# A change to a kernel

A Trainium2 kernel in raw Bass. Each change is traced through the code before it is run; then its result is given, and at the end why.

## The inputs

The reference program's inputs, by name, type and shape:

~~~text
dense_ctx: float32 [512, 16]
ids: int32 [512, 64]
tbl_0: float32 [1000, 16]
tbl_1: float32 [1250, 16]
tbl_2: float32 [125000, 16]
tbl_3: float32 [12500, 16]
tbl_4: float32 [1250, 16]
tbl_5: float32 [1250, 16]
tbl_6: float32 [1250, 16]
tbl_7: float32 [12500, 16]
tbl_8: float32 [125000, 16]
tbl_9: float32 [1000, 16]
tbl_10: float32 [12500, 16]
tbl_11: float32 [1250, 16]
tbl_12: float32 [12500, 16]
tbl_13: float32 [12500, 16]
tbl_14: float32 [125000, 16]
tbl_15: float32 [125000, 16]
tbl_16: float32 [12500, 16]
tbl_17: float32 [1250, 16]
tbl_18: float32 [125000, 16]
tbl_19: float32 [1250, 16]
tbl_20: float32 [1250, 16]
tbl_21: float32 [1000, 16]
tbl_22: float32 [12500, 16]
tbl_23: float32 [125000, 16]
tbl_24: float32 [1250, 16]
tbl_25: float32 [1000, 16]
tbl_26: float32 [12500, 16]
tbl_27: float32 [1000, 16]
tbl_28: float32 [12500, 16]
tbl_29: float32 [12500, 16]
tbl_30: float32 [125000, 16]
tbl_31: float32 [1000, 16]
tbl_32: float32 [12500, 16]
tbl_33: float32 [125000, 16]
tbl_34: float32 [12500, 16]
tbl_35: float32 [1250, 16]
tbl_36: float32 [125000, 16]
tbl_37: float32 [1250, 16]
tbl_38: float32 [12500, 16]
tbl_39: float32 [1000, 16]
tbl_40: float32 [12500, 16]
tbl_41: float32 [1250, 16]
tbl_42: float32 [1000, 16]
tbl_43: float32 [125000, 16]
tbl_44: float32 [125000, 16]
tbl_45: float32 [1000, 16]
tbl_46: float32 [125000, 16]
tbl_47: float32 [1250, 16]
tbl_48: float32 [1250, 16]
tbl_49: float32 [1000, 16]
tbl_50: float32 [1000, 16]
tbl_51: float32 [125000, 16]
tbl_52: float32 [1250, 16]
tbl_53: float32 [1000, 16]
tbl_54: float32 [1000, 16]
tbl_55: float32 [1250, 16]
tbl_56: float32 [125000, 16]
tbl_57: float32 [1000, 16]
tbl_58: float32 [1000, 16]
tbl_59: float32 [1000, 16]
tbl_60: float32 [1000, 16]
tbl_61: float32 [1000, 16]
tbl_62: float32 [1250, 16]
tbl_63: float32 [1250, 16]
W_top1: float32 [400, 512]
b_top1: float32 [512]
W_top2: float32 [512, 256]
b_top2: float32 [256]
W_top3: float32 [256, 1]
L0_rec_W0: float32 [4096, 128]
L0_rec_W1: float32 [8192, 128]
L0_rec_W2: float32 [8192, 128]
~~~

## The kernel

This version passes the check below. Parts that the changes do not touch are left out, as marked.

~~~python
from contextlib import ExitStack
import concourse.bass as bass
from concourse import mybir
F32 = mybir.dt.float32
F32R = mybir.dt.float32r
I32 = mybir.dt.int32
U32 = mybir.dt.uint32
ALU = mybir.AluOpType
ACT = mybir.ActivationFunctionType
AX_X = mybir.AxisListType.X
P = 128
FIELDS, DIM, BATCH = 64, 16, 512
NF = 128
CH = 512
SAMPLES = CH // DIM
CHUNKS = BATCH * DIM // CH
PER_BLOCK = P // SAMPLES
BLOCKS = CHUNKS // PER_BLOCK
XA, RB = 8, 16
N_X = FIELDS // XA
N_Y = FIELDS // RB
N_H = NF // RB
PAIR = 2
SUB = CH // P
SUB_B = P // DIM
HALF_B = SUB_B // 2
RING = 4
PROD = 4
HI = 3
RAW_AT = (3, 7)
LAG = 2
W2_I, W2_SLOTS = 4, 2
HIDDEN1, HIDDEN2, DENSE = 512, 256, 16
LAYER1_EARLY = 6
L1_A = [(1, c, a, c) for c in range(LAYER1_EARLY) for a in range(0, N_X, PAIR)]
L0 = [(0, c, a, c) for c in range(N_Y) for a in range(0, 2 * c + 2, PAIR)]
L0_MID = [(l, c, a, j + LAYER1_EARLY) for l, c, a, j in L0]
L1_B = [(1, c, a, c + N_Y) for c in range(LAYER1_EARLY, N_H) for a in range(0, N_X, PAIR)]
GROUPS = L1_A + L0_MID + L1_B
GROUPS_LAST = L1_A + [(1, c, a, c) for c in range(LAYER1_EARLY, N_H) for a in range(0, N_X, PAIR)]
N_G, N_R = len(GROUPS), N_Y + N_H
L0_END = len(L1_A) + len(L0)
W0_TILES = [(c, a) for c in range(N_Y) for a in range(2 * c + 2)]
KINDS = [("pool", "dve", "pool", "raw" if c in RAW_AT else "dve") for c in range(N_H)]
def kind_of(group):
    layer, c, a, _ = group
    return KINDS[c][a // PAIR] if layer else "raw"
def places(groups, *kinds):
    return [g for g, x in enumerate(groups) if kind_of(x) in kinds]
def split_places(groups):
    return places(groups, "pool", "dve")
N_SPLIT, N_POOL, N_DVE = (len(places(GROUPS, *k)) for k in (("pool", "dve"), ("pool",), ("dve",)))
W1_SPLIT = {(c, a + i): n for n, (c, a, i) in enumerate(
    (c, a, i) for c in range(N_H) for a in range(0, N_X, PAIR) if KINDS[c][a // PAIR] != "raw" for i in range(PAIR))}
W1_RAW = {(c, a + i): n for n, (c, a, i) in enumerate(
    (c, a, i) for c in range(N_H) for a in range(0, N_X, PAIR) if KINDS[c][a // PAIR] == "raw" for i in range(PAIR))}
XCOL_AT = 0
XT_AT = (1, 2, 3, 4)
H2T_AT = 6
G_AT = (9, 13)
F_LOADS = FIELDS // W2_I
F_AT = tuple(16 + 3 * k // 2 for k in range(F_LOADS))
X_LOADS_AT = 5
RHS_LEAD = 8
NEXT_H_AT = L0_END + 4
def first_of(groups, g):
    return g == 0 or groups[g - 1][3] != groups[g][3]
def first_place(groups, j):
    return next(g for g, x in enumerate(groups) if x[3] == j)
def groups_before(t, g):
    return t * N_G + (len(L0) + g)
def rhs_before(t, j):
    return t * N_R + (N_Y + j)
def prod_slot(q, g):
    return (len(L0) + N_G * (q + 1) + g) % PROD
assert PER_BLOCK * N_G % PROD == 0
def back(groups, start, g, depth, *kinds):
    here = places(groups, *kinds)
    ahead = L0 if start else GROUPS
    there = [x - len(ahead) for x in places(ahead, *kinds)]
    every = there + here
    at = every.index(g) - depth
    return every[at] if at >= 0 else None
def side_before(bt, q):
    if q < 0:
        return 4
    return bt * 21 + (5 + 4 * q + (4 if q > 2 else 0))
def build(nc, ins, out):
    with ExitStack() as ctx:
        def sb(name, shape, dt=F32):
            return ctx.enter_context(nc.sbuf_tensor(f"{name}_sb", shape, dt))
        def psum(name, shape):
            return ctx.enter_context(nc.psum_tensor(name, shape, F32))
        def sem(name):
            return ctx.enter_context(nc.semaphore(name))
        x_dram = nc.dram_tensor("x_scratch", [FIELDS, CHUNKS * CH], F32, kind="Internal").ap()
        h1_dram = nc.dram_tensor("h1_scratch", [NF, CHUNKS * CH], F32, kind="Internal").ap()
        ident = sb("ident", [P, P])
        mask = sb("mask", [P, HALF_B])
        w0 = sb("w0", [P, len(W0_TILES), NF])
        w1_raw = sb("w1_raw", [P, len(W1_RAW), NF])
        w1_hi = sb("w1_hi", [P, len(W1_SPLIT), NF], F32R)
        w1_lo = sb("w1_lo", [P, len(W1_SPLIT), NF], F32R)
        w2 = sb("w2", [P, W2_SLOTS, W2_I, NF])
        ids = sb("ids", [P, BLOCKS, FIELDS], I32)
        ids_now = sb("ids_now", [P, FIELDS], I32)
        rows = sb("rows", [P, FIELDS, DIM])
        xt = sb("xt", [FIELDS, P, DIM])
        x_tiles = sb("x_tiles", [P, 2, N_X, CH])
        rhs_ring = sb("rhs_ring", [P, RING, CH])
        hi = sb("hi", [P, HI, PAIR, CH], F32R)
# ... lines 112 to 122 left out
        w0_back = x_tiles[:, 1].rearrange("p a n -> p (a n)")[:, 0:len(W0_TILES) * NF]
        w1_whole = gsum[:].rearrange("p i b -> p (i b)")[:, 0:len(W1_SPLIT) * NF]
        w1_hi_flat = w1_hi[:].rearrange("p k n -> p (k n)")
        w1_lo_flat = w1_lo[:].rearrange("p k n -> p (k n)")
# ... lines 127 to 139 left out
        side = psum("side", [P, 2, CH])
        ids_loaded = sem("ids_loaded")
        consts_loaded = sem("consts_loaded")
        w0_loaded = sem("w0_loaded")
        w0_summed = sem("w0_summed")
        w1_loaded = sem("w1_loaded")
        w1_hi_ready = sem("w1_hi_ready")
        w1_lo_ready = sem("w1_lo_ready")
        w2_loaded = [sem(f"w2_loaded{k}") for k in range(W2_SLOTS)]
        w2_free = sem("w2_free")
        top_loaded = sem("top_loaded")
        ids_copied = sem("ids_copied")
        rows_gathered = sem("rows_gathered")
        x_stored = sem("x_stored")
        x_loaded = [sem(f"x_loaded{k}") for k in range(2)]
        rhs_loaded = [sem(f"rhs_loaded{k}") for k in range(RING)]
        rhs_ready = sem("rhs_ready")
        prod_ready = sem("prod_ready")
# ... lines 158 to 164 left out
        side_filled = sem("side_filled")
        side_copied = sem("side_copied")
# ... lines 167 to 171 left out
        pe_passed = sem("pe_passed")
        pool_passed = sem("pool_passed")
        block = ctx.enter_context(nc.Block())
        def each_chunk(eng, chunk):
            chunk(0, -1, 0)
            with eng.Fori(0, BLOCKS - 1) as bt:
                for q in range(PER_BLOCK):
                    chunk(bt, q, bt * PER_BLOCK + (q + 1))
            for q in range(PER_BLOCK - 1):
                chunk(BLOCKS - 1, q, (BLOCKS - 1) * PER_BLOCK + q + 1)
        def is_last(t):
            return isinstance(t, int) and t == CHUNKS - 1
        def groups_of(t):
            return GROUPS_LAST if is_last(t) else GROUPS
        def makes_xt(bt, q):
            return q == 2 and not (isinstance(bt, int) and bt == BLOCKS - 1)
        def wait_lo(eng, kind, t, index):
            if kind == "pool":
                eng.wait_ge(lo_pool_ready, t * N_POOL + (index + 1))
            else:
                eng.wait_ge(lo_dve_ready, t * N_DVE + (index + 1))
        @block.sync
        def _(sp):
            def load_x(t, par):
                cols = bass.ds(t * CH, CH)
                for a in range(N_X):
                    src = x_dram[a * XA:(a + 1) * XA, cols].unsqueeze(1).to_broadcast([XA, RB, CH])
                    sp.dma_start(x_tiles[:, par, a, :], src).then_inc(x_loaded[par], 16)
            def load_rhs(slot, src):
                rep = src.unsqueeze(0).to_broadcast([XA, RB, CH])
                sp.dma_start(rhs_ring[:, slot, :], rep).then_inc(rhs_loaded[slot], 16)
            sp.dma_start(ids[:], ins["ids"].rearrange("(t p) f -> p t f", p=P)).then_inc(ids_loaded, 16)
            sp.dma_start(ident[:], ins["identity"]).then_inc(consts_loaded, 16)
            sp.dma_start(mask[:], ins["sample_mask"]).then_inc(consts_loaded, 16)
            sp.dma_start(w0[:], ins["w0_tiles"][0]).then_inc(w0_loaded, 16)
            sp.dma_start(w0_back, ins["w0_tiles"][1].rearrange("p t n -> p (t n)")).then_inc(w0_loaded, 16)
            sp.dma_start(w1_whole, ins["w1_split"]).then_inc(w1_loaded, 16)
            sp.dma_start(w1_raw[:], ins["w1_raw"]).then_inc(w1_loaded, 16)
            sp.wait_ge(x_stored, 16)
            load_x(0, 0)
            for c in range(N_Y):
                load_rhs(c % RING, x_dram[c * RB:(c + 1) * RB, 0:CH])
            def w2_load(bt, k):
                sp.wait_ge(w2_free, bt * F_LOADS + (k + 1))
                sp.dma_start(w2[:, k % W2_SLOTS], ins["w2_rows"][:, k * W2_I:(k + 1) * W2_I, :]).then_inc(
                    w2_loaded[k % W2_SLOTS], 16)
            def load_place(q, t, j, last=False):
                if not (q < 0 and N_Y + j < RING):
                    sp.wait_ge(rhs_ready, rhs_before(t, j - (RING - 1)))
                layer, c = next((x[0], x[1]) for x in (GROUPS_LAST if last else GROUPS) if x[3] == j)
                source, cols = (h1_dram, bass.ds(t * CH, CH)) if layer else (x_dram, bass.ds(t * CH + CH, CH))
                load_rhs((N_Y + j) % RING, source[c * RB:(c + 1) * RB, cols])
            def first_places(t, q):
                sp.wait_ge(h1_stored, t * 16 + 16)
                for j in range(2):
                    load_place(q, t, j)
            first_places(0, -1)
            def chunk(bt, q, t):
                last = is_last(t)
                w2_done = 0
                for g in range(len(groups_of(t))):
                    if g == X_LOADS_AT:
                        sp.wait_ge(prod_ready, groups_before(t, 0))
                        if q < 0:
                            sp.wait_ge(w0_summed, 1)
                        if q == 2 and not last:
                            sp.wait_ge(x_stored, bt * 16 + 32)
                        if not last:
                            load_x(t + 1, q % 2)
                        else:
                            for dst, src in (
                                (wt1[:, 0:3, :], ins["W_top1"][0:3 * P, :].rearrange("(k p) n -> p k n", p=P)),
                                (wt1[0:DENSE, 3, :], ins["W_top1"][3 * P:3 * P + DENSE, :]),
                                (wt2, ins["W_top2"].rearrange("(k p) n -> p k n", p=P)),
                                (wt3, ins["w_top3_cols"]), (bt1, ins["b_top1_cols"]),
                                (bt2, ins["b_top2_cols"]), (dense, ins["dense_rows"]),
                            ):
                                sp.dma_start(dst, src).then_inc(top_loaded, 16)
                    for j in range(2, N_H if last else N_R):
                        if g == max(first_place(groups_of(t), j) - RHS_LEAD, 0):
                            load_place(q, t, j, last)
                    while q == 3 and w2_done < F_LOADS and F_AT[max(w2_done - W2_SLOTS, 0)] < g:
                        w2_load(bt, w2_done)
                        w2_done += 1
                    if g == NEXT_H_AT and not last:
                        first_places(t + 1, (q + 1) % PER_BLOCK)
                for k in range(w2_done, F_LOADS if q == 3 else 0):
                    w2_load(bt, k)
            each_chunk(sp, chunk)
            for k in range(F_LOADS):
                w2_load(BLOCKS - 1, k)
            sp.wait_ge(hid_copied, 7)
            sp.dma_start(out.rearrange("b o -> o b"), y).then_inc(y_stored, 16)
            sp.wait_ge(y_stored, 16)
        @block.gpsimd
        def _(pool):
            def gather(bt, part):
                if part == 0:
                    if not isinstance(bt, int) or bt > 0:
                        pool.wait_ge(rows_gathered, bt * (16 * FIELDS))
                    pool.tensor_copy(ids_now[:], ids[:, bass.ds(bt, 1), :].rearrange("p o f -> p (o f)")).then_inc(ids_copied, 1)
                    pool.wait_ge(ids_copied, bt + 1)
                    pool.sem_inc(pool_passed, 1)
                for f in range(part * FIELDS // 4, (part + 1) * FIELDS // 4):
                    pool.indirect_dma_start(
                        rows[:, f, :], None, ins[f"tbl_{f}"],
                        bass.IndirectOffsetOnAxis(ap=ids_now[:, f:f + 1].bitcast(U32), axis=0),
                    ).then_inc(rows_gathered, 16)
            def diagonal(bt, q, half):
                for s in range(2 * half, 2 * half + 2):
                    src = xcol[:, q % 2, s, :].unsqueeze(1).to_broadcast([P, HALF_B, FIELDS])
                    on = mask[:].unsqueeze(2).to_broadcast([P, HALF_B, FIELDS])
                    pool.tensor_tensor(xdiag[:, s % 2], src, on, ALU.mult).then_inc(xdiag_ready, 1)
            def chunk(bt, q, t, to_gather=None):
                groups = groups_of(t)
                before = side_before(bt, q)
                g_uses = before + (6 if makes_xt(bt, q) else 2)
                for g, x in enumerate(groups):
                    if g == 0 and q >= 0:
                        pool.wait_ge(side_copied, before)
                        diagonal(bt, q, 0)
                    if g == G_AT[0] + 1 and q >= 0:
                        pool.wait_ge(side_filled, g_uses + 1)
                        diagonal(bt, q, 1)
                    if g == len(L1_A) and to_gather:
                        if to_gather[1] == 0:
                            pool.wait_ge(side_copied, before + 5)
                        gather(*to_gather)
                    if kind_of(x) == "pool":
                        subtract(groups, q, t, g)
            def subtract(groups, q, t, g):
                e, slot = split_places(groups).index(g), prod_slot(q, g)
                pool.wait_ge(hi_ready, t * N_SPLIT + (e + 1))
                pool.tensor_tensor(lo[:, slot], prod[:, slot], hi[:, e % HI].bitcast(F32),
                                   ALU.subtract).then_inc(lo_pool_ready, 1)
            pool.wait_ge(ids_loaded, 16)
            for part in range(4):
                gather(0, part)
            pool.wait_ge(consts_loaded, 32)
            pool.wait_ge(side_copied, 4)
            gather(1, 0)
            chunk(0, -1, 0, (1, 1))
            chunk(0, 0, 1, (1, 2))
            chunk(0, 1, 2, (1, 3))
            with pool.Fori(0, BLOCKS - 2) as bt:
                for part in range(4):
                    here = (bt, part + 2) if part < 2 else (bt + 1, part - 2)
                    chunk(*here, bt * PER_BLOCK + (3 + part), (bt + 2, part))
            for t in range(PER_BLOCK * (BLOCKS - 2) + 3, CHUNKS):
                chunk((t - 1) // PER_BLOCK, (t - 1) % PER_BLOCK, t)
            pool.wait_ge(side_copied, side_before(BLOCKS - 1, 2) + 4)
            diagonal(BLOCKS - 1, 3, 0)
            pool.wait_ge(side_filled, side_before(BLOCKS - 1, 2) + 4 + 2)
            diagonal(BLOCKS - 1, 3, 1)
        @block.vector
        def _(dve):
            dve.wait_ge(w0_loaded, 32)
            w0_flat = w0[:].rearrange("p t n -> p (t n)")
            dve.tensor_tensor(w0_flat, w0_flat, w0_back, ALU.add).then_inc(w0_summed, 1)
            dve.wait_ge(w1_hi_ready, 1)
            dve.tensor_tensor(w1_lo_flat, w1_whole, w1_hi_flat.bitcast(F32), ALU.subtract).then_inc(w1_lo_ready, 1)
            def operands(par, a, bank):
                return x_tiles[:, par, a:a + PAIR, :], rhs[:, bank:bank + 1, :].to_broadcast([P, PAIR, CH])
            def sum_over_d(layer, src, t):
                dve.tensor_reduce(
                    z[:, layer, bass.ds(t * SAMPLES, SAMPLES)], src[:].rearrange("p (b d) -> p b d", d=DIM),
                    AX_X, ALU.add).then_inc(z_summed, 1)
            for g, (_, c, a, j) in enumerate(L0):
                if first_of(L0, g):
                    dve.wait_ge(rhs_ready, j + 1)
                if g == 0:
                    dve.wait_ge(x_loaded[0], 16 * N_X)
                if g >= PROD:
                    dve.wait_ge(prod_used, g - (PROD - 1))
                dve.tensor_tensor(prod[:, g % PROD], *operands(0, a, j % 2), ALU.mult).then_inc(prod_ready, 1)
            dve.wait_ge(h1_copied, 1)
            sum_over_d(0, h1, 0)
            def product(groups, bt, q, t, g):
                layer, c, a, j = groups[g]
                kind = kind_of(groups[g])
                if first_of(groups, g):
                    dve.wait_ge(rhs_ready, rhs_before(t, j) + 1)
                if layer == 0 and g == len(L1_A):
                    dve.wait_ge(x_loaded[q % 2], 16 * N_X if q < 0 else bt * (32 * N_X) + 16 * N_X * (2 + q // 2))
                par = (q + 1) % 2 if layer else q % 2
                if kind == "dve":
                    d = places(groups, "dve").index(g)
                    if q >= 0 or d > 0:
                        dve.wait_ge(lo_dve_ready, t * N_DVE + d)
                    dve.tensor_tensor(prod_ps[:], *operands(par, a, j % 2), ALU.mult).then_inc(prod_ready, 1)
                    return
                wait_slot(t, g)
# ... lines 364 to 366 left out
            def subtract(groups, q, t, g):
                e = split_places(groups).index(g)
                dve.wait_ge(hi_ready, t * N_SPLIT + (e + 1))
                wait_slot(t, g)
                dve.tensor_tensor(lo[:, prod_slot(q, g)], prod_ps[:], hi[:, e % HI].bitcast(F32),
                                  ALU.subtract).then_inc(lo_dve_ready, 1)
            def chunk(bt, q, t):
                last = is_last(t)
                groups = groups_of(t)
                for g in range(len(groups)):
                    if g == 8 and q >= 0:
                        dve.wait_ge(h2_copied, t)
                        sum_over_d(1, h2, t - 1)
                    if g == L0_END + 3 and not last:
                        dve.wait_ge(h1_copied, t + 2)
                        sum_over_d(0, h1, t + 1)
                    product(groups, bt, q, t, g)
                    if g > 0 and kind_of(groups[g - 1]) == "dve":
                        subtract(groups, q, t, g - 1)
# ... lines 386 to 389 left out
        def _(act):
            def copy_rhs(slot, bank, loads, free):
                act.wait_ge(rhs_loaded[slot], loads)
                if free is not None:
                    act.wait_ge(prod_ready, free)
                act.activation(rhs[:, bank, :], rhs_ring[:, slot, :], ACT.Copy).then_inc(rhs_ready, 1)
            def copy_xt(k, before):
                act.wait_ge(side_filled, before + 1)
                dst = xt[:, :, 4 * k:4 * k + 4].rearrange("f b d -> f d b")
                act.activation(dst, side[0:FIELDS, 0, :].rearrange("f (d b) -> f d b", d=4), ACT.Copy).then_inc(side_copied, 1)
            def store_xt(bt, before):
                act.wait_ge(side_copied, before)
                act.dma_start(x_dram[:, bass.ds(bt * (P * DIM), P * DIM)], xt[:].rearrange("f b d -> f (b d)")).then_inc(x_stored, 16)
            def copy_h1(t, bank):
                first = isinstance(t, int) and t == 0
                act.wait_ge(prod_used, len(L0) if first else groups_before(t, L0_END - N_G))
                if not first:
                    act.wait_ge(h1_stored, t * 16)
                    act.wait_ge(z_summed, 1 if isinstance(t, int) and t == 1 else t * 2 - 2)
                act.activation(h1[:], acc[:, bank, :], ACT.Copy).then_inc(h1_copied, 1)
                act.wait_ge(h1_copied, t + 1)
                act.dma_start(h1_dram[:, bass.ds(t * CH, CH)], h1[:]).then_inc(h1_stored, 16)
# ... lines 412 to 414 left out
            def copy_h2t(before):
                act.wait_ge(side_filled, before + 1)
                act.activation(h2t[:].rearrange("p s n -> p (s n)"), side[:, 0, :], ACT.Copy).then_inc(side_copied, 1)
# ... lines 418 to 429 left out
            def round_hi(groups, q, t, g):
# ... lines 431 to 437 left out
                else:
                    src = prod[:, prod_slot(q, g)]
                act.activation(hi[:, e % HI], src, ACT.Copy).then_inc(hi_ready, 1)
            act.wait_ge(w1_loaded, 32)
            act.activation(w1_hi_flat, w1_whole, ACT.Copy).then_inc(w1_hi_ready, 1)
            for k in range(4):
                copy_xt(k, k)
            store_xt(0, 4)
            for c in range(N_Y):
                copy_rhs(c % RING, c % 2, 16, None if c < 2 else sum(1 for x in L0 if x[3] <= c - 2))
            copy_h1(0, 0)
            def chunk(bt, q, t):
                last = is_last(t)
                groups = groups_of(t)
                before = side_before(bt, q)
                def copy(j):
                    if j < 2:
                        done = -(N_X // PAIR) if j == 0 else 0
                    else:
                        done = sum(1 for x in groups if x[3] <= j - 2)
                    slot = (N_Y + j) % RING
                    loads = t * (16 * N_R // RING) + 16 * ((N_Y + j) // RING + 1)
                    copy_rhs(slot, j % 2, loads, groups_before(t, done))
                def side_work(g, before):
                    if g == XCOL_AT:
                        if q >= 0:
                            copy_h2(t - 1, q % 2)
                        act.wait_ge(side_filled, before + 1)
                        act.activation(xcol[:, (q + 1) % 2], side[:, 0, 0:SUB * FIELDS].rearrange("p (s f) -> p s f", s=SUB),
                                       ACT.Copy).then_inc(side_copied, 1)
                        before = before + 1
                    if g in XT_AT and makes_xt(bt, q):
                        if g == XT_AT[0]:
                            act.wait_ge(x_stored, bt * 16 + 16)
                        copy_xt(XT_AT.index(g), before)
                        before = before + 1
                        if g == XT_AT[-1]:
                            store_xt(bt + 1, before)
                    if q >= 0 and g == H2T_AT:
                        copy_h2t(before)
                        before = before + 1
                    if q >= 0 and g in G_AT:
                        copy_g(q, G_AT.index(g), before)
                        before = before + 1
                    if g == L0_END and not last:
                        copy_h1(t + 1, q % 2)
                    return before
                for g in range(len(groups)):
                    j = groups[g][3]
                    if first_of(groups, g):
                        if j == 0:
                            copy(0)
                        if j + 1 <= groups[-1][3]:
                            copy(j + 1)
                    if kind_of(groups[g]) != "raw":
                        round_hi(groups, q, t, g)
                    if g >= LAG:
                        before = side_work(g - LAG, before)
                for g in range(len(groups) - LAG, len(groups)):
                    before = side_work(g, before)
                if q == 3:
                    copy_z3(bt, before)
# ... lines 500 to 513 left out
            act.wait_ge(hid_done, 7)
            act.activation(y, side[0:1, 0, :], ACT.Copy).then_inc(hid_copied, 1)
        @block.tensor
        def _(pe):
            def side_free(before):
                pe.wait_ge(side_copied, before)
                pe.sem_inc(pe_passed, 1)
            def turn_xt(k, bt, before):
                if k == 0:
                    pe.wait_ge(rows_gathered, bt * (16 * FIELDS) + 16 * FIELDS)
                    pe.sem_inc(pe_passed, 1)
                if not isinstance(before, int) or before > 0:
                    side_free(before)
                for d in range(4):
                    last = pe.transpose(side[0:FIELDS, 0, d * P:(d + 1) * P], rows[:, :, 4 * k + d], ident[:])
                last.then_inc(side_filled, 1)
            def layer0(g, n, slot, bank):
                _, c, a, _ = L0[g]
                pe.wait_ge(prod_ready, n + 1)
                for i in range(PAIR):
                    mm = pe.matmul(acc[:, bank, :], w0[:, W0_TILES.index((c, a + i)), :], prod[:, slot, i, :],
                                   start=g == 0 and i == 0, stop=g == len(L0) - 1 and i == PAIR - 1,
                                   skip_group_check=True)
                mm.then_inc(prod_used, 1)
# ... lines 538 to 578 left out
            def contract_w2(bt, k, before):
                if k == 0:
                    pe.wait_ge(side_copied, before)
                pe.wait_ge(w2_loaded[k % W2_SLOTS], bt * (16 * F_LOADS // W2_SLOTS) + 16 * (k // W2_SLOTS + 1))
                for i in range(W2_I):
                    mm = pe.matmul(side[:, 0, 0:P], w2[:, k % W2_SLOTS, i, :], gsum[:, k * W2_I + i, :],
                                   start=k == 0 and i == 0, stop=k == F_LOADS - 1 and i == W2_I - 1,
                                   skip_group_check=True)
                mm.then_inc(w2_free, 1)
                if k == F_LOADS - 1:
                    pe.drain().then_inc(side_filled, 1)
            pe.sem_inc(w2_free, W2_SLOTS)
            pe.wait_ge(consts_loaded, 32)
            for k in range(4):
                turn_xt(k, 0, k)
            pe.wait_ge(w0_summed, 1)
            for g in range(len(L0)):
                layer0(g, g, g % PROD, 0)
            pe.wait_ge(w1_lo_ready, 1)
            def chunk(bt, q, t):
                groups = groups_of(t)
                before = side_before(bt, q)
                loads = 0
                for g, (layer, c, a, j) in enumerate(groups):
                    if g == 0:
                        pe.wait_ge(h1_copied, t + 1)
                    if g == XCOL_AT:
                        side_free(before)
                        for s in range(SUB):
                            xs = xt[:, (q + 1) % 4 * SAMPLES + s * SUB_B:(q + 1) % 4 * SAMPLES + (s + 1) * SUB_B, :]
                            mm = pe.transpose(side[:, 0, s * FIELDS:(s + 1) * FIELDS], xs.rearrange("f b d -> f (b d)"),
                                              ident[0:FIELDS, 0:FIELDS])
                        mm.then_inc(side_filled, 1)
                        before = before + 1
                    if g in XT_AT and makes_xt(bt, q):
                        turn_xt(XT_AT.index(g), bt + 1, before)
                        before = before + 1
                    if q >= 0 and g == H2T_AT:
                        pe.wait_ge(h2_copied, t)
                        turn_h2(before)
                        before = before + 1
                    if q >= 0 and g in G_AT:
                        form_g(bt, q, G_AT.index(g), before)
                        before = before + 1
                    if q == 3 and g in F_AT:
                        contract_w2(bt, loads, before)
                        loads += 1
                    if layer == 0:
                        layer0(g - len(L1_A), groups_before(t, g), prod_slot(q, g), q % 2)
                    else:
                        layer1(groups, q, t, g)
            each_chunk(pe, chunk)
            pe.wait_ge(h2_copied, CHUNKS)
            tail = side_before(BLOCKS - 1, 2) + 4
            turn_h2(tail)
# ... lines 634 to 656 left out
def kernel(**inputs):
    import numpy as np
    import concourse.bacc as bacc
    from concourse.bass_utils import run_bass_kernel_spmd
    f = {k: np.ascontiguousarray(np.asarray(v)) for k, v in inputs.items()}
    arrays = {f"tbl_{i}": f[f"tbl_{i}"] for i in range(FIELDS)}
    arrays["ids"] = f["ids"]
    for name in ("W_top1", "W_top2"):
        arrays[name] = f[name]
    pairs0 = f["L0_rec_W0"].reshape(FIELDS, FIELDS, NF)
# ... lines 667 to 672 left out
    arrays["w0_tiles"] = np.ascontiguousarray(np.stack([np.stack(there, 1), np.stack(back, 1)]))
    pairs1 = f["L0_rec_W1"].reshape(N_X, XA, N_H, RB, NF)
    w1_tiles = pairs1.transpose(1, 3, 2, 0, 4).reshape(P, N_H, N_X, NF)
    arrays["w1_split"] = np.ascontiguousarray(np.concatenate([w1_tiles[:, c, a] for c, a in W1_SPLIT], 1))
    arrays["w1_raw"] = np.ascontiguousarray(np.stack([w1_tiles[:, c, a] for c, a in W1_RAW], 1))
# ... lines 678 to 683 left out
    arrays["sample_mask"] = np.ascontiguousarray(np.tile(np.kron(np.eye(HALF_B), np.ones((DIM, 1))), (2, 1)).astype(np.float32))
    nc = bacc.Bacc("TRN2", target_bir_lowering=False, num_devices=1)
    ins = {k: nc.dram_tensor(k, a.shape, mybir.dt.from_np(a.dtype), kind="ExternalInput").ap() for k, a in arrays.items()}
    out = nc.dram_tensor("out", (BATCH, 1), F32, kind="ExternalOutput").ap()
# ... lines 688 to 691 left out
~~~

## The check

Each version is built for the chip and then run in the instruction-level simulator with its race detector on. The run must end, and the outputs must be finite and agree with the reference within bounds. A version can fail by a data race, a semaphore race, a deadlock, NaN or inf, wrong values, a read of memory that it has not written, or a refusal by the build. The simulator fills memory that was never written with NaN and refuses most reads of bytes that still belong to an earlier tile. The race detector takes semaphore waits and drains, with what follows from them, as order. Queue order serves between TensorE's matmuls and transposes, except in the row-tile case below; on another engine it does not order a compute instruction's write after an earlier compute instruction's read, whatever the distance. It also counts as data races, when nothing orders them, two engines on one PSUM bank and 32-partition quadrant, reads included; two matmuls from different row tiles of one tiling mode into one bank and quadrant; and two Pool instructions in which different Q7 cores both read or both write the same 16 partitions, the cores being counted from each operand's start partition. A wait on an engine's compute instruction covers its earlier compute instructions. Most reads of SBUF or PSUM bytes last written under another tensor's name are refused, padding included.

## Change 1, to the kernel above

~~~diff
--- before.py
+++ after.py
@@ -25,22 +25,28 @@
 SUB_B = P // DIM
 HALF_B = SUB_B // 2
 RING = 4
-PROD = 4
+PROD = 6
 HI = 3
-RAW_AT = (3, 7)
+RAW_AT = range(8)
 LAG = 2
 W2_I, W2_SLOTS = 4, 2
+STEP_F = P // SAMPLES
+STEPS = FIELDS // STEP_F
+QUARTERS = N_Y
 HIDDEN1, HIDDEN2, DENSE = 512, 256, 16
-LAYER1_EARLY = 6
-L1_A = [(1, c, a, c) for c in range(LAYER1_EARLY) for a in range(0, N_X, PAIR)]
-L0 = [(0, c, a, c) for c in range(N_Y) for a in range(0, 2 * c + 2, PAIR)]
-L0_MID = [(l, c, a, j + LAYER1_EARLY) for l, c, a, j in L0]
-L1_B = [(1, c, a, c + N_Y) for c in range(LAYER1_EARLY, N_H) for a in range(0, N_X, PAIR)]
-GROUPS = L1_A + L0_MID + L1_B
-GROUPS_LAST = L1_A + [(1, c, a, c) for c in range(LAYER1_EARLY, N_H) for a in range(0, N_X, PAIR)]
+ORDER = [(1, 0), (1, 1), (1, 2), (1, 3), (1, 4), (1, 5), (0, 0), (0, 1), (0, 2), (0, 3), (1, 6), (1, 7)]
+def groups_for(order):
+    return [(layer, c, a, j) for j, (layer, c) in enumerate(order)
+            for a in range(0, N_X if layer else 2 * c + 2, PAIR)]
+L0 = groups_for([(0, c) for c in range(N_Y)])
+GROUPS = groups_for(ORDER)
+GROUPS_LAST = groups_for([x for x in ORDER if x[0]])
+L0_AT = [g for g, x in enumerate(GROUPS) if x[0] == 0]
+L0_END = L0_AT[-1] + 1
 N_G, N_R = len(GROUPS), N_Y + N_H
-L0_END = len(L1_A) + len(L0)
 W0_TILES = [(c, a) for c in range(N_Y) for a in range(2 * c + 2)]
+def quarter(k):
+    return slice(k * STEPS // QUARTERS, (k + 1) * STEPS // QUARTERS)
 KINDS = [("pool", "dve", "pool", "raw" if c in RAW_AT else "dve") for c in range(N_H)]
 def kind_of(group):
     layer, c, a, _ = group
@@ -55,12 +61,12 @@
 W1_RAW = {(c, a + i): n for n, (c, a, i) in enumerate(
     (c, a, i) for c in range(N_H) for a in range(0, N_X, PAIR) if KINDS[c][a // PAIR] == "raw" for i in range(PAIR))}
 XCOL_AT = 0
-XT_AT = (1, 2, 3, 4)
 H2T_AT = 6
 G_AT = (9, 13)
 F_LOADS = FIELDS // W2_I
 F_AT = tuple(16 + 3 * k // 2 for k in range(F_LOADS))
 X_LOADS_AT = 5
+X_STORE_AT = 38
 RHS_LEAD = 8
 NEXT_H_AT = L0_END + 4
 def first_of(groups, g):
@@ -73,7 +79,7 @@
     return t * N_R + (N_Y + j)
 def prod_slot(q, g):
     return (len(L0) + N_G * (q + 1) + g) % PROD
-assert PER_BLOCK * N_G % PROD == 0
+assert PER_BLOCK * N_G % PROD == 0 and N_SPLIT % HI == 0
 def back(groups, start, g, depth, *kinds):
     here = places(groups, *kinds)
     ahead = L0 if start else GROUPS
@@ -83,8 +89,8 @@
     return every[at] if at >= 0 else None
 def side_before(bt, q):
     if q < 0:
-        return 4
-    return bt * 21 + (5 + 4 * q + (4 if q > 2 else 0))
+        return 0
+    return bt * (4 * PER_BLOCK + 1) + (1 + 4 * q)
 def build(nc, ins, out):
     with ExitStack() as ctx:
         def sb(name, shape, dt=F32):
@@ -102,10 +108,11 @@
         w1_hi = sb("w1_hi", [P, len(W1_SPLIT), NF], F32R)
         w1_lo = sb("w1_lo", [P, len(W1_SPLIT), NF], F32R)
         w2 = sb("w2", [P, W2_SLOTS, W2_I, NF])
-        ids = sb("ids", [P, BLOCKS, FIELDS], I32)
-        ids_now = sb("ids_now", [P, FIELDS], I32)
-        rows = sb("rows", [P, FIELDS, DIM])
-        xt = sb("xt", [FIELDS, P, DIM])
+        ids = sb("ids", [P, CHUNKS, STEPS], I32)
+        table_rows = sb("table_rows", [P, STEPS], I32)
+        rows_now = sb("rows_now", [P, STEPS], I32)
+        rows = sb("rows", [P, 2, STEPS, DIM])
+        xt = sb("xt", [FIELDS, CH])
         x_tiles = sb("x_tiles", [P, 2, N_X, CH])
         rhs_ring = sb("rhs_ring", [P, RING, CH])
         hi = sb("hi", [P, HI, PAIR, CH], F32R)
@@ -148,9 +155,13 @@
         w2_loaded = [sem(f"w2_loaded{k}") for k in range(W2_SLOTS)]
         w2_free = sem("w2_free")
         top_loaded = sem("top_loaded")
-        ids_copied = sem("ids_copied")
+        rows_known = sem("rows_known")
+        first_gathered = [sem(f"first_gathered{k}") for k in range(QUARTERS)]
         rows_gathered = sem("rows_gathered")
+        first_stored = [sem(f"first_stored{k}") for k in range(QUARTERS)]
         x_stored = sem("x_stored")
+        x_first_loaded = [sem(f"x_first_loaded{k}") for k in range(QUARTERS)]
+        xt_loaded = sem("xt_loaded")
         x_loaded = [sem(f"x_loaded{k}") for k in range(2)]
         rhs_loaded = [sem(f"rhs_loaded{k}") for k in range(RING)]
         rhs_ready = sem("rhs_ready")
@@ -183,8 +194,8 @@
             return isinstance(t, int) and t == CHUNKS - 1
         def groups_of(t):
             return GROUPS_LAST if is_last(t) else GROUPS
-        def makes_xt(bt, q):
-            return q == 2 and not (isinstance(bt, int) and bt == BLOCKS - 1)
+        def gathers(t):
+            return not isinstance(t, int) or t + 2 < CHUNKS
         def wait_lo(eng, kind, t, index):
             if kind == "pool":
                 eng.wait_ge(lo_pool_ready, t * N_POOL + (index + 1))
@@ -192,25 +203,42 @@
                 eng.wait_ge(lo_dve_ready, t * N_DVE + (index + 1))
         @block.sync
         def _(sp):
+            def x_tile_rows(a, t):
+                src = x_dram[a * XA:(a + 1) * XA, bass.ds(t * CH, CH)]
+                return src.unsqueeze(1).to_broadcast([XA, RB, CH])
             def load_x(t, par):
-                cols = bass.ds(t * CH, CH)
                 for a in range(N_X):
-                    src = x_dram[a * XA:(a + 1) * XA, cols].unsqueeze(1).to_broadcast([XA, RB, CH])
-                    sp.dma_start(x_tiles[:, par, a, :], src).then_inc(x_loaded[par], 16)
+                    sp.dma_start(x_tiles[:, par, a, :], x_tile_rows(a, t)).then_inc(x_loaded[par], 16)
+            def load_xt(t):
+                sp.dma_start(xt[:], x_dram[:, bass.ds(t * CH, CH)]).then_inc(xt_loaded, 16)
+            def store_rows(t, slot, steps, stored):
+                for f in range(STEP_F):
+                    dst = x_dram[STEP_F * steps.start + f:STEP_F * steps.stop:STEP_F, bass.ds(t * CH, CH)]
+                    sp.dma_start(dst.rearrange("s (b d) -> b s d", d=DIM),
+                                 rows[f * SAMPLES:(f + 1) * SAMPLES, slot, steps, :]).then_inc(stored, 16)
             def load_rhs(slot, src):
                 rep = src.unsqueeze(0).to_broadcast([XA, RB, CH])
                 sp.dma_start(rhs_ring[:, slot, :], rep).then_inc(rhs_loaded[slot], 16)
-            sp.dma_start(ids[:], ins["ids"].rearrange("(t p) f -> p t f", p=P)).then_inc(ids_loaded, 16)
+            def first_x(k):
+                sp.wait_ge(first_stored[k], 16 * STEP_F)
+                for a in range(k * N_X // QUARTERS, (k + 1) * N_X // QUARTERS):
+                    sp.dma_start(x_tiles[:, 0, a, :], x_tile_rows(a, 0)).then_inc(x_first_loaded[k], 16)
+                load_rhs(k % RING, x_dram[k * RB:(k + 1) * RB, 0:CH])
+            sp.dma_start(ids[:], ins["ids_steps"]).then_inc(ids_loaded, 16)
+            sp.dma_start(table_rows[:], ins["table_rows"]).then_inc(ids_loaded, 16)
+            sp.dma_start(w0[:], ins["w0_tiles"][0]).then_inc(w0_loaded, 16)
+            sp.dma_start(w0_back, ins["w0_tiles"][1].rearrange("p t n -> p (t n)")).then_inc(w0_loaded, 16)
+            for k in range(QUARTERS):
+                sp.wait_ge(first_gathered[k], 16 * STEPS // QUARTERS)
+                store_rows(0, 0, quarter(k), first_stored[k])
+                if k:
+                    first_x(k - 1)
+            first_x(QUARTERS - 1)
+            load_xt(0)
             sp.dma_start(ident[:], ins["identity"]).then_inc(consts_loaded, 16)
             sp.dma_start(mask[:], ins["sample_mask"]).then_inc(consts_loaded, 16)
-            sp.dma_start(w0[:], ins["w0_tiles"][0]).then_inc(w0_loaded, 16)
-            sp.dma_start(w0_back, ins["w0_tiles"][1].rearrange("p t n -> p (t n)")).then_inc(w0_loaded, 16)
-            sp.dma_start(w1_whole, ins["w1_split"]).then_inc(w1_loaded, 16)
-            sp.dma_start(w1_raw[:], ins["w1_raw"]).then_inc(w1_loaded, 16)
-            sp.wait_ge(x_stored, 16)
-            load_x(0, 0)
-            for c in range(N_Y):
-                load_rhs(c % RING, x_dram[c * RB:(c + 1) * RB, 0:CH])
+            sp.wait_ge(rows_gathered, 16 * STEPS)
+            store_rows(1, 1, slice(0, STEPS), x_stored)
             def w2_load(bt, k):
                 sp.wait_ge(w2_free, bt * F_LOADS + (k + 1))
                 sp.dma_start(w2[:, k % W2_SLOTS], ins["w2_rows"][:, k * W2_I:(k + 1) * W2_I, :]).then_inc(
@@ -234,10 +262,12 @@
                         sp.wait_ge(prod_ready, groups_before(t, 0))
                         if q < 0:
                             sp.wait_ge(w0_summed, 1)
-                        if q == 2 and not last:
-                            sp.wait_ge(x_stored, bt * 16 + 32)
+                        if not last:
+                            sp.wait_ge(x_stored, t * (16 * STEP_F) + 16 * STEP_F)
                         if not last:
                             load_x(t + 1, q % 2)
+                            sp.wait_ge(side_copied, side_before(bt, q) + 1)
+                            load_xt(t + 1)
                         else:
                             for dst, src in (
                                 (wt1[:, 0:3, :], ins["W_top1"][0:3 * P, :].rearrange("(k p) n -> p k n", p=P)),
@@ -248,11 +278,16 @@
                             ):
                                 sp.dma_start(dst, src).then_inc(top_loaded, 16)
                     for j in range(2, N_H if last else N_R):
-                        if g == max(first_place(groups_of(t), j) - RHS_LEAD, 0):
+                        start = first_place(groups_of(t), j)
+                        earliest = 0 if groups_of(t)[start][0] else X_LOADS_AT
+                        if g == max(start - RHS_LEAD, earliest):
                             load_place(q, t, j, last)
                     while q == 3 and w2_done < F_LOADS and F_AT[max(w2_done - W2_SLOTS, 0)] < g:
                         w2_load(bt, w2_done)
                         w2_done += 1
+                    if g == X_STORE_AT and gathers(t):
+                        sp.wait_ge(rows_gathered, t * (16 * STEPS) + 16 * STEPS * 2)
+                        store_rows(t + 2, (q + 1) % 2, slice(0, STEPS), x_stored)
                     if g == NEXT_H_AT and not last:
                         first_places(t + 1, (q + 1) % PER_BLOCK)
                 for k in range(w2_done, F_LOADS if q == 3 else 0):
@@ -265,27 +300,26 @@
             sp.wait_ge(y_stored, 16)
         @block.gpsimd
         def _(pool):
-            def gather(bt, part):
-                if part == 0:
-                    if not isinstance(bt, int) or bt > 0:
-                        pool.wait_ge(rows_gathered, bt * (16 * FIELDS))
-                    pool.tensor_copy(ids_now[:], ids[:, bass.ds(bt, 1), :].rearrange("p o f -> p (o f)")).then_inc(ids_copied, 1)
-                    pool.wait_ge(ids_copied, bt + 1)
+            def gather(t, slot, k, gathered):
+                if k == 0:
+                    pool.tensor_tensor(rows_now[:], ids[:, bass.ds(t, 1), :].rearrange("p o s -> p (o s)"),
+                                       table_rows[:], ALU.add).then_inc(rows_known, 1)
+                    pool.wait_ge(rows_known, t + 1)
                     pool.sem_inc(pool_passed, 1)
-                for f in range(part * FIELDS // 4, (part + 1) * FIELDS // 4):
+                for s in range(STEPS)[quarter(k)]:
                     pool.indirect_dma_start(
-                        rows[:, f, :], None, ins[f"tbl_{f}"],
-                        bass.IndirectOffsetOnAxis(ap=ids_now[:, f:f + 1].bitcast(U32), axis=0),
-                    ).then_inc(rows_gathered, 16)
+                        rows[:, slot, s, :], None, ins["tables"],
+                        bass.IndirectOffsetOnAxis(ap=rows_now[:, s:s + 1].bitcast(U32), axis=0),
+                    ).then_inc(gathered, 16)
             def diagonal(bt, q, half):
                 for s in range(2 * half, 2 * half + 2):
                     src = xcol[:, q % 2, s, :].unsqueeze(1).to_broadcast([P, HALF_B, FIELDS])
                     on = mask[:].unsqueeze(2).to_broadcast([P, HALF_B, FIELDS])
                     pool.tensor_tensor(xdiag[:, s % 2], src, on, ALU.mult).then_inc(xdiag_ready, 1)
-            def chunk(bt, q, t, to_gather=None):
+            def chunk(bt, q, t):
                 groups = groups_of(t)
                 before = side_before(bt, q)
-                g_uses = before + (6 if makes_xt(bt, q) else 2)
+                g_uses = before + 2
                 for g, x in enumerate(groups):
                     if g == 0 and q >= 0:
                         pool.wait_ge(side_copied, before)
@@ -293,10 +327,15 @@
                     if g == G_AT[0] + 1 and q >= 0:
                         pool.wait_ge(side_filled, g_uses + 1)
                         diagonal(bt, q, 1)
-                    if g == len(L1_A) and to_gather:
-                        if to_gather[1] == 0:
-                            pool.wait_ge(side_copied, before + 5)
-                        gather(*to_gather)
+                    if x[0] == 0 and first_of(groups, g) and gathers(t):
+                        if x[1] == 0:
+                            pool.wait_ge(rows_gathered, t * (16 * STEPS) + 16 * STEPS)
+                            if q < 0:
+                                for k in range(QUARTERS):
+                                    pool.wait_ge(first_stored[k], 16 * STEP_F)
+                            else:
+                                pool.wait_ge(x_stored, t * (16 * STEP_F))
+                        gather(t + 2, (q + 1) % 2, x[1], rows_gathered)
                     if kind_of(x) == "pool":
                         subtract(groups, q, t, g)
             def subtract(groups, q, t, g):
@@ -304,21 +343,15 @@
                 pool.wait_ge(hi_ready, t * N_SPLIT + (e + 1))
                 pool.tensor_tensor(lo[:, slot], prod[:, slot], hi[:, e % HI].bitcast(F32),
                                    ALU.subtract).then_inc(lo_pool_ready, 1)
-            pool.wait_ge(ids_loaded, 16)
-            for part in range(4):
-                gather(0, part)
+            pool.wait_ge(ids_loaded, 32)
+            for k in range(QUARTERS):
+                gather(0, 0, k, first_gathered[k])
+            for k in range(QUARTERS):
+                pool.wait_ge(first_gathered[k], 16 * STEPS // QUARTERS)
+            for k in range(QUARTERS):
+                gather(1, 1, k, rows_gathered)
             pool.wait_ge(consts_loaded, 32)
-            pool.wait_ge(side_copied, 4)
-            gather(1, 0)
-            chunk(0, -1, 0, (1, 1))
-            chunk(0, 0, 1, (1, 2))
-            chunk(0, 1, 2, (1, 3))
-            with pool.Fori(0, BLOCKS - 2) as bt:
-                for part in range(4):
-                    here = (bt, part + 2) if part < 2 else (bt + 1, part - 2)
-                    chunk(*here, bt * PER_BLOCK + (3 + part), (bt + 2, part))
-            for t in range(PER_BLOCK * (BLOCKS - 2) + 3, CHUNKS):
-                chunk((t - 1) // PER_BLOCK, (t - 1) % PER_BLOCK, t)
+            each_chunk(pool, chunk)
             pool.wait_ge(side_copied, side_before(BLOCKS - 1, 2) + 4)
             diagonal(BLOCKS - 1, 3, 0)
             pool.wait_ge(side_filled, side_before(BLOCKS - 1, 2) + 4 + 2)
@@ -328,8 +361,6 @@
             dve.wait_ge(w0_loaded, 32)
             w0_flat = w0[:].rearrange("p t n -> p (t n)")
             dve.tensor_tensor(w0_flat, w0_flat, w0_back, ALU.add).then_inc(w0_summed, 1)
-            dve.wait_ge(w1_hi_ready, 1)
-            dve.tensor_tensor(w1_lo_flat, w1_whole, w1_hi_flat.bitcast(F32), ALU.subtract).then_inc(w1_lo_ready, 1)
             def operands(par, a, bank):
                 return x_tiles[:, par, a:a + PAIR, :], rhs[:, bank:bank + 1, :].to_broadcast([P, PAIR, CH])
             def sum_over_d(layer, src, t):
@@ -339,11 +370,12 @@
             for g, (_, c, a, j) in enumerate(L0):
                 if first_of(L0, g):
                     dve.wait_ge(rhs_ready, j + 1)
-                if g == 0:
-                    dve.wait_ge(x_loaded[0], 16 * N_X)
+                    dve.wait_ge(x_first_loaded[c], 16 * N_X // QUARTERS)
                 if g >= PROD:
                     dve.wait_ge(prod_used, g - (PROD - 1))
                 dve.tensor_tensor(prod[:, g % PROD], *operands(0, a, j % 2), ALU.mult).then_inc(prod_ready, 1)
+            dve.wait_ge(w1_hi_ready, 1)
+            dve.tensor_tensor(w1_lo_flat, w1_whole, w1_hi_flat.bitcast(F32), ALU.subtract).then_inc(w1_lo_ready, 1)
             dve.wait_ge(h1_copied, 1)
             sum_over_d(0, h1, 0)
             def product(groups, bt, q, t, g):
@@ -351,8 +383,9 @@
                 kind = kind_of(groups[g])
                 if first_of(groups, g):
                     dve.wait_ge(rhs_ready, rhs_before(t, j) + 1)
-                if layer == 0 and g == len(L1_A):
-                    dve.wait_ge(x_loaded[q % 2], 16 * N_X if q < 0 else bt * (32 * N_X) + 16 * N_X * (2 + q // 2))
+                if layer == 0 and g == L0_AT[0]:
+                    loads = 1 if q < 0 else (q + 2) // 2
+                    dve.wait_ge(x_loaded[q % 2], 16 * N_X if q < 0 else bt * (32 * N_X) + 16 * N_X * loads)
                 par = (q + 1) % 2 if layer else q % 2
                 if kind == "dve":
                     d = places(groups, "dve").index(g)
@@ -393,13 +426,6 @@
                 if free is not None:
                     act.wait_ge(prod_ready, free)
                 act.activation(rhs[:, bank, :], rhs_ring[:, slot, :], ACT.Copy).then_inc(rhs_ready, 1)
-            def copy_xt(k, before):
-                act.wait_ge(side_filled, before + 1)
-                dst = xt[:, :, 4 * k:4 * k + 4].rearrange("f b d -> f d b")
-                act.activation(dst, side[0:FIELDS, 0, :].rearrange("f (d b) -> f d b", d=4), ACT.Copy).then_inc(side_copied, 1)
-            def store_xt(bt, before):
-                act.wait_ge(side_copied, before)
-                act.dma_start(x_dram[:, bass.ds(bt * (P * DIM), P * DIM)], xt[:].rearrange("f b d -> f (b d)")).then_inc(x_stored, 16)
             def copy_h1(t, bank):
                 first = isinstance(t, int) and t == 0
                 act.wait_ge(prod_used, len(L0) if first else groups_before(t, L0_END - N_G))
@@ -438,13 +464,12 @@
                 else:
                     src = prod[:, prod_slot(q, g)]
                 act.activation(hi[:, e % HI], src, ACT.Copy).then_inc(hi_ready, 1)
+            act.dma_start(w1_whole, ins["w1_split"]).then_inc(w1_loaded, 16)
+            act.dma_start(w1_raw[:], ins["w1_raw"]).then_inc(w1_loaded, 16)
+            for c in range(N_Y):
+                copy_rhs(c % RING, c % 2, 16, None if c < 2 else sum(1 for x in L0 if x[3] <= c - 2))
             act.wait_ge(w1_loaded, 32)
             act.activation(w1_hi_flat, w1_whole, ACT.Copy).then_inc(w1_hi_ready, 1)
-            for k in range(4):
-                copy_xt(k, k)
-            store_xt(0, 4)
-            for c in range(N_Y):
-                copy_rhs(c % RING, c % 2, 16, None if c < 2 else sum(1 for x in L0 if x[3] <= c - 2))
             copy_h1(0, 0)
             def chunk(bt, q, t):
                 last = is_last(t)
@@ -466,13 +491,6 @@
                         act.activation(xcol[:, (q + 1) % 2], side[:, 0, 0:SUB * FIELDS].rearrange("p (s f) -> p s f", s=SUB),
                                        ACT.Copy).then_inc(side_copied, 1)
                         before = before + 1
-                    if g in XT_AT and makes_xt(bt, q):
-                        if g == XT_AT[0]:
-                            act.wait_ge(x_stored, bt * 16 + 16)
-                        copy_xt(XT_AT.index(g), before)
-                        before = before + 1
-                        if g == XT_AT[-1]:
-                            store_xt(bt + 1, before)
                     if q >= 0 and g == H2T_AT:
                         copy_h2t(before)
                         before = before + 1
@@ -515,18 +533,6 @@
             act.activation(y, side[0:1, 0, :], ACT.Copy).then_inc(hid_copied, 1)
         @block.tensor
         def _(pe):
-            def side_free(before):
-                pe.wait_ge(side_copied, before)
-                pe.sem_inc(pe_passed, 1)
-            def turn_xt(k, bt, before):
-                if k == 0:
-                    pe.wait_ge(rows_gathered, bt * (16 * FIELDS) + 16 * FIELDS)
-                    pe.sem_inc(pe_passed, 1)
-                if not isinstance(before, int) or before > 0:
-                    side_free(before)
-                for d in range(4):
-                    last = pe.transpose(side[0:FIELDS, 0, d * P:(d + 1) * P], rows[:, :, 4 * k + d], ident[:])
-                last.then_inc(side_filled, 1)
             def layer0(g, n, slot, bank):
                 _, c, a, _ = L0[g]
                 pe.wait_ge(prod_ready, n + 1)
@@ -588,13 +594,11 @@
                 if k == F_LOADS - 1:
                     pe.drain().then_inc(side_filled, 1)
             pe.sem_inc(w2_free, W2_SLOTS)
-            pe.wait_ge(consts_loaded, 32)
-            for k in range(4):
-                turn_xt(k, 0, k)
             pe.wait_ge(w0_summed, 1)
             for g in range(len(L0)):
                 layer0(g, g, g % PROD, 0)
             pe.wait_ge(w1_lo_ready, 1)
+            pe.wait_ge(consts_loaded, 32)
             def chunk(bt, q, t):
                 groups = groups_of(t)
                 before = side_before(bt, q)
@@ -603,15 +607,14 @@
                     if g == 0:
                         pe.wait_ge(h1_copied, t + 1)
                     if g == XCOL_AT:
-                        side_free(before)
+                        if q >= 0:
+                            pe.wait_ge(side_copied, before)
+                        pe.wait_ge(xt_loaded, t * 16 + 16)
+                        pe.sem_inc(pe_passed, 1)
                         for s in range(SUB):
-                            xs = xt[:, (q + 1) % 4 * SAMPLES + s * SUB_B:(q + 1) % 4 * SAMPLES + (s + 1) * SUB_B, :]
-                            mm = pe.transpose(side[:, 0, s * FIELDS:(s + 1) * FIELDS], xs.rearrange("f b d -> f (b d)"),
+                            mm = pe.transpose(side[:, 0, s * FIELDS:(s + 1) * FIELDS], xt[:, s * P:(s + 1) * P],
                                               ident[0:FIELDS, 0:FIELDS])
                         mm.then_inc(side_filled, 1)
-                        before = before + 1
-                    if g in XT_AT and makes_xt(bt, q):
-                        turn_xt(XT_AT.index(g), bt + 1, before)
                         before = before + 1
                     if q >= 0 and g == H2T_AT:
                         pe.wait_ge(h2_copied, t)
@@ -624,7 +627,7 @@
                         contract_w2(bt, loads, before)
                         loads += 1
                     if layer == 0:
-                        layer0(g - len(L1_A), groups_before(t, g), prod_slot(q, g), q % 2)
+                        layer0(L0_AT.index(g), groups_before(t, g), prod_slot(q, g), q % 2)
                     else:
                         layer1(groups, q, t, g)
             each_chunk(pe, chunk)
@@ -659,8 +662,12 @@
     import concourse.bacc as bacc
     from concourse.bass_utils import run_bass_kernel_spmd
     f = {k: np.ascontiguousarray(np.asarray(v)) for k, v in inputs.items()}
-    arrays = {f"tbl_{i}": f[f"tbl_{i}"] for i in range(FIELDS)}
-    arrays["ids"] = f["ids"]
+    tables = [f[f"tbl_{i}"] for i in range(FIELDS)]
+    arrays = {"tables": np.concatenate(tables)}
+    first_row = np.cumsum([0] + [len(x) for x in tables[:-1]]).astype(np.int32).reshape(STEPS, STEP_F)
+    arrays["table_rows"] = np.ascontiguousarray(np.repeat(first_row.T, SAMPLES, axis=0))
+    by_step = f["ids"].reshape(CHUNKS, SAMPLES, STEPS, STEP_F).transpose(3, 1, 0, 2)
+    arrays["ids_steps"] = np.ascontiguousarray(by_step.reshape(P, CHUNKS, STEPS))
     for name in ("W_top1", "W_top2"):
         arrays[name] = f[name]
     pairs0 = f["L0_rec_W0"].reshape(FIELDS, FIELDS, NF)
~~~

### Trace

1. Hunks in diff order.
- Constants: PROD 4 to 6, RAW_AT to range(8), new STEP_F, STEPS, QUARTERS; the group lists come from ORDER. This touches prod and lo slots, hi slots and w1 sizes.
- XT_AT goes, X_STORE_AT = 38 comes; an assert on N_SPLIT; side_before is renumbered.
- Buffers: ids, table_rows, rows_now, rows (two slots), xt [64, 512].
- Semaphores: rows_known, first_gathered, first_stored, x_first_loaded, xt_loaded; x_stored keeps its name with new counts.
- SP: per-quarter first stores and loads, load_xt, store_rows; w1 loads move to ACT; x_stored waits in each chunk; the rhs lead has a floor.
- Pool: gather by steps from one table; each_chunk replaces the special loop.
- DVE: w1_lo moves after the L0 products; new waits on x_first_loaded; a new x_loaded count.
- ACT and PE: copy_xt, store_xt, turn_xt and side_free go; PE waits on xt_loaded.
- Host: tables, table_rows, ids_steps.

2. Sizes. SAMPLES = 32, CHUNKS = 16, PER_BLOCK = 4, BLOCKS = 4, STEP_F = 4, STEPS = 16. ORDER gives 24 layer-1 groups, 10 layer-0 groups, 8 layer-1 groups, so N_G = 42 and L0_AT is 24..33, the same order as before. Does the slot arithmetic hold? 4 * 42 = 168 divides by 6, and prod_slot becomes (10 + g) % 6, continuing the first ten groups at g % 6. Kinds are pool, dve, pool, raw for every c, so N_SPLIT = 24, N_POOL = 16, N_DVE = 8; 24 % 3 = 0 keeps `e % HI` continuous over chunks. No two dve groups adjoin, so `subtract(groups, q, t, g - 1)` always comes before the next dve product. The body of wait_slot and part of round_hi are left out. This part closes as far as printed.

3. Space. w1_hi and w1_lo fall from 60 to 48 tiles (12288 bytes together), w1_raw rises from 4 to 16 (6144). rows falls by 2048, xt by 6144, the id buffers by 128. prod rises by 8192, and lo by as much if it is separate; the allocations of prod and lo are left out, so the total cannot be formed. w1_whole needs 48 * 128 floats of gsum, less than before.

4. Host layout. Does partition f * 32 + sample, step s, mean field 4s + f? `transpose(3, 1, 0, 2)` puts the field within a step first and the sample second; `np.repeat(first_row.T, SAMPLES, axis=0)` matches. The Pool add has int32 on both inputs and the output, which the Trainium skill describes as an exact wrapping add on GPSIMD. store_rows writes x_dram rows 4 * start + f in steps of 4, again field 4s + f. Shapes are [32, S, 16] on both sides.

5. First gathers. Pool waits ids_loaded 32 (two loads). Each quarter makes 4 DMAs, so first_gathered[k] ends at 64 = `16 * STEPS // QUARTERS`. All four are waited on before gather(1) rewrites rows_now. SP stores 4 DMAs per quarter, so first_stored[k] is 64, as first_x waits. Quarter k covers fields 16k..16k+15, exactly tiles 2k and 2k+1 and rhs rows 16k. load_xt(0) follows the wait on the last quarter. Consts are issued without any wait on Pool's consts wait, so no cycle appears there.

6. Steady gathers. At t, Pool waits rows_gathered 256t + 256 and, for q >= 0, x_stored 64t, the store that frees slot (q + 1) % 2. At t = 0 the first_stored waits serve instead. Chunk t + 2 goes to that slot; SP waits 256t + 512 before storing, which is chunks 1..t+2. At t = 13 the last gather is chunk 15; t = 14 makes none. At g == 5 SP waits x_stored 64t + 64, the stores of chunks 1..t+1. All match.

7. side counts. Each chunk with q >= 0 uses xcol, h2t and two g; each block adds one: bt * 17 + 1 + 4q. After (0, 3): 13 + 4 + 1 = 18 = side_before(1, 0). load_xt(t + 1) waits `side_before(bt, q) + 1`, the xcol copy, which ACT makes after PE's side_filled; so PE has read xt. PE waits xt_loaded 16t + 16. xcol work on ACT comes at g = 2, needing only early products, so SP's new wait does not close a cycle.

8. Moved w1 work. DVE reads w1_whole after w1_hi_ready; gsum is refilled by copy_g (left out) in later chunks, after ACT waits on prod_ready counts of DVE products that follow w1_lo. w0_back in x_tiles[:, 1] is overwritten by load_x(1, 1) only after `sp.wait_ge(w0_summed, 1)`.

9. x_loaded counts. The initial load of x(0) now raises x_first_loaded, so x_loaded[0] loses 128 and x_loaded[1] loses nothing. Loads by `load_x(t + 1, q % 2)`, 8 DMAs of 16 each:
- t = 0, q = -1: bank 1, x_loaded[1] = 128.
- t = 1, q = 0: bank 0, x_loaded[0] = 128.
- t = 2, q = 1: bank 1, x_loaded[1] = 256.
- t = 3, q = 2: bank 0, 256.
- t = 4, q = 3: bank 1, 384.

The waits use `(q + 2) // 2`: q = 0 gives 1 (128, right); q = 1 gives 3 // 2 = 1 (128, needs 256); q = 2 gives 2 (256, right); q = 3 gives 5 // 2 = 2 (256, needs 384). The bt term of 256 per block is right, so both odd values are one load short in every full block. Before, 2 + q // 2 gave 2, 2, 3, 3, which fitted both banks.

10. Is the short wait covered by something else? At t = 2, g = 24, DVE waits x_loaded[1] >= 128, already met by x(1). It then reads x_tiles[:, 1, 0:2], while SP's DMAs of x(3) into that bank were issued at g = 5. DVE also waits on rhs_ready, through ACT's rhs_loaded of other DMAs. The Trainium skill's DMA page says that completion is not FIFO per issuing engine. SP never waits on x_loaded; xt_loaded and x_stored belong to other DMAs. PE and ACT have no printed wait on x_loaded either. By x_loaded alone, the read and the DMA write of x_tiles[:, 1] are unordered.

11. Could the semaphore itself be called racing instead? The threshold 128 is met only by the eight DMAs of x(1), which DVE already awaited at t = 0; SP starts the next load into the bank behind a prod_ready wait of later products. So the wait is merely too early, not ambiguous.

12. Ranking. No deadlock or build refusal follows from the printed lines. The short count at q = 1 and q = 3 exists on every schedule; even if the DMA usually lands in time, the wait on x_loaded does not prove it. Stale x values would be finite, behind the race report. The forecast is a data race on x_tiles bank 1, first at t = 2.

Verdict before the run: it fails with a data race (chance of passing: 4 in 100).

### Result

The version failed with a semaphore race.

~~~text
SemaphoreRace: DVE (I-3200) waits for semaphore $128 x_loaded1 >= 256, which can be met by SP (I-361) (incremented it to 144), SP (I-366) (incremented it to 160), SP (I-371) (incremented it to 176), SP (I-376) (incremented it to 192), SP (I-381) (incremented it to 208), SP (I-386) (incremented it to 224), SP (I-391) (incremented it to 240), SP (I-396) (incremented it to 256) and also by SP (I-689) (incremented it to 272), SP (I-694) (incremented it to 288), SP (I-699) (incremented it to 304), SP (I-704) (incremented it to 320), SP (I-709) (incremented it to 336), SP (I-714) (incremented it to 352), SP (I-719) (incremented it to 368), SP (I-724) (incremented it to 384): on hardware the wait may pass after either.
~~~

## Trying a fix

Step 9 found the short count. The message shows its q = 3 case at t = 4: `x_loaded1 >= 256` counts x(3), ending at 256, while x(5) raises 272 to 384. Rounding must give 1, 2, 2, 3 for q = 0 to 3.

~~~diff
--- before.py
+++ after.py
@@ -385,5 +385,5 @@
                     dve.wait_ge(rhs_ready, rhs_before(t, j) + 1)
                 if layer == 0 and g == L0_AT[0]:
-                    loads = 1 if q < 0 else (q + 2) // 2
+                    loads = 1 if q < 0 else (q + 3) // 2
                     dve.wait_ge(x_loaded[q % 2], 16 * N_X if q < 0 else bt * (32 * N_X) + 16 * N_X * loads)
                 par = (q + 1) % 2 if layer else q % 2
~~~

Bank 1 now waits for 256 at t = 2 and 384 at t = 4, bank 0 still for 128 and 256; each block adds 256. DVE thus awaits x(3) before the products that release x(5), so no later load can meet the count. Every awaited load is issued at g = 5, before place 24, so no cycle is added. The main risk is a hidden fault in left-out slot or tail lines. Chance of passing: 85 in 100.

The patched version passed the check.

The pass bears out the counts 1, 2, 2, 3: the semaphore race is gone, and no second fault shows in the check; the patched version was not run on a chip. The patch cures the fault, because DVE now waits for the load whose data it reads. No part of the change is given up and no order is added beyond that. The other printed waits on `x_loaded` need no mending.

## Why change 1 failed

An increment that a wait does not count is safe if it is ordered after the wait or after the increments that the wait counted; it races if it is ordered after neither and the wait can be met by it in place of one of them. That is how the check treats a wait for at least a count. Before the change, `2 + q // 2` also counted the initial load into bank 0, and it fitted both banks.

The Trainium skill's DMA page says that only the full count shows that data landed, and the short waits do not ask for the counts of x(3) and x(5). Not run on a chip.

The trace in hindsight. Step 9 found the line and both short counts. Step 11 then dismissed the kind of failure that was reported: "The threshold 128 is met only by the eight DMAs of x(1), which DVE already awaited at t = 0". That holds for t = 2 alone; the conclusion was carried to q = 3 without testing the 256 already listed in step 9.

At t = 4 DVE's last wait on x_loaded[1] was for 128, so x(3) is still unawaited. SP's `sp.wait_ge(prod_ready, groups_before(t, 0))` asks there for 4 * 42 + 10 = 178, products up to t = 3 only, and the x_stored wait beside it asks only for stores that SP issued by t = 3. Neither orders the x(5) increments after DVE's wait or after those of x(3).

Step 12 therefore ranked only a data race. The message does not name the pair of step 10, DVE's read of bank 1 at t = 2 against the x(3) DMAs. The patched version waits for 256 there.

To carry over. When a change to the initial loads shifts the counts of alternating semaphores, tabulate every wait against every increment for each parity. For each threshold, ask whether the increments that it does not count are ordered after the wait, or after the increments that it does count; if they are ordered after neither and can meet the wait in place of a counted one, they race. Ask separately whether data is read early: at t = 2 the short wait for 128 is no semaphore race, since x(3) is ordered after the increments of x(1), yet by itself it does not order the read of x(3).
